# A change to a kernel

A Trainium2 kernel in raw Bass. Each change is traced through the code before it is run; then its result is given, and at the end why.

## The inputs

The reference program's inputs, by name, type and shape:

~~~text
x: float32 [8, 128, 256]
ctx_2048: float32 [8, 128, 256]
mask_Bx1x2048_fk1: float32 [8, 1, 256]
L0_attn_Wq: float32 [256, 2048]
L0_attn_Wk: float32 [256, 2048]
L0_attn_Wv: float32 [256, 4096]
L0_attn_Wo: float32 [4096, 256]
L0_attn_Wa: float32 [256, 16]
L0_attn_Wb: float32 [256, 16]
L0_attn_qcw: float32 [2048, 4]
L0_attn_qcb: float32 [2048]
L0_attn_kcw: float32 [2048, 4]
L0_attn_kcb: float32 [2048]
L0_attn_vcw: float32 [4096, 4]
L0_attn_vcb: float32 [4096]
L0_xattn_Wq: float32 [128, 128]
L0_xattn_bq: float32 [128]
L0_xattn_Wk: float32 [128, 128]
L0_xattn_bk: float32 [128]
L0_xattn_Wv: float32 [128, 128]
L0_xattn_bv: float32 [128]
L0_ffn_router_w: float32 [8, 256]
L0_ffn_shared_gate: float32 [176, 256]
L0_ffn_shared_up: float32 [176, 256]
L0_ffn_shared_down: float32 [256, 176]
L0_ffn_w_gate: float32 [8, 176, 256]
L0_ffn_w_up: float32 [8, 176, 256]
L0_ffn_w_down: float32 [8, 256, 176]
~~~

## The kernel

This version passes the check below. Parts that the changes do not touch are left out, as marked.

~~~python
from contextlib import ExitStack
import numpy as np
import concourse.bass as bass
from concourse import mybir
F32, F16, BF16 = mybir.dt.float32, mybir.dt.float16, mybir.dt.bfloat16
ACT = mybir.ActivationFunctionType
ALU = mybir.AluOpType
AX = mybir.AxisListType
P = 128
B, T, H = 8, 128, 256
CH = H // P
HK, DK, VE = 16, 128, 256
TAPS = 4
TILES = 2 + VE // P
G = 2
NB = B // G
TOK = NB * T
STEPS = HK * G
LOOPS = STEPS // 4 - 2
LEVELS = 7
XH, XD = 16, 8
NE, NI, NIH = 8, 176, 88
# ... lines 23 to 26 left out
UNITS = B * 8
LAG = 6
# ... lines 29 to 67 left out
def need(eng, sem, value):
    if isinstance(value, int) and value <= 0:
        return
    eng.wait_ge(sem, value)
# ... lines 72 to 79 left out
def build(nc, d, out):
    with ExitStack() as whole:
        def sem(name):
            return whole.enter_context(nc.semaphore(name))
        def sb(name, shape, dt, ctx=whole):
            return ctx.enter_context(nc.sbuf_tensor(name, shape, dt))
        psum = whole.enter_context(nc.psum_tensor("psum", [P, 8, 512], F32))
        bank = [psum[:, n, :] for n in range(4)]
        quad = psum[:, 4:8, :]
# ... lines 89 to 93 left out
        mv = sb("mv", [P, B, 2], F32)
        lnv = sb("lnv", [P, B], F32)
        rstd = sb("rstd", [P, B], F32)
        epsc = sb("epsc", [P, 1], F32)
        stackcol = sb("stackcol", [P, 4], F32)
        maskrow = sb("maskrow", [P, B, H], F32)
        maskcol = sb("maskcol", [P, B, 2], F32)
        wqs = sb("wqs", [P, 4, P], F32)
        wks = sb("wks", [P, 4, P], F32)
        wvt = sb("wvt", [P, P], F32)
        bvrow = sb("bvrow", [P, P], F32)
        bias5 = sb("bias5", [5, 2, 4, P], F16)
        mask5 = sb("mask5", [5, B, H], F16)
        kst = sb("kst", [P, B, 4, H], F16)
        vv = sb("vv", [P, B, 2, P], F32)
# ... lines 109 to 146 left out
        decay = lb("decay", [P, NB, 2, T], F32)
        lm = lb("lm", [P, 4, NB, 2, T], F32)
        ct = lb("ct", [P, 4, LEVELS, NB, T], F16)
        ux = lb("ux", [P, 2, NB, 2, T], F16)
        t1b = lb("t1b", [P, NB, T], F16)
        t1c = lb("t1c", [P, NB, T], F16)
        x0h = lb("x0h", [P, NB, T], F16)
        x0f = lb("x0f", [P, NB, T], F32)
        r16 = lb("r16", [P, NB, T], F16)
# ... lines 156 to 166 stand in the diff
            return sb(name, shape, dt, late)
        wgb = fb("wgb", [P, CH, NE, NI], BF16)
        wub = fb("wub", [P, CH, NE, NI], BF16)
        wdb = fb("wdb", [NIH, NE, 2, H], BF16)
        xm = fb("xm", [P, B, H], F32)
        qh = fb("qh", [P, 2, 2 * H], F16)
        qst = fb("qst", [P, 4, 2, H], F16)
        mx = fb("mx", [P, 2, 2, 4, 2], F32)
        mxs = fb("mxs", [P, 2, 2, 4, 2], F32)
        mrow = fb("mrow", [P, 2, 2, 2, 4, 32], F16)
        et = fb("et", [P, 4, 4, 2, H], F32)
        vz = fb("vz", [P, 2, 2, 4, 160], F32)
        oz = fb("oz", [P, 160], F32)
        lden = fb("lden", [P, H], F32)
        rden = fb("rden", [P, 2, H], F32)
        rmask = fb("rmask", [P, 2, H], F32)
        oadd = fb("oadd", [P, 2, H], F32)
        ft = fb("ft", [P, CH, B * T], F32)
        ftb = fb("ftb", [P, CH, B * T], BF16)
        sgt = fb("sgt", [P, CH, NI], F32)
        sut = fb("sut", [P, CH, NI], F32)
        sdt = fb("sdt", [NIH, 2, H], F32)
        rwt = fb("rwt", [P, CH, NE], F32)
        iota8 = fb("iota8", [P, NE], F32)
        logit = fb("logit", [P, B, NE], F32)
        expl = fb("expl", [P, B, NE], F32)
        nmax = fb("nmax", [P, B], F32)
        esum = fb("esum", [P, B], F32)
        ersum = fb("ersum", [P, B], F32)
        top = fb("top", [P, B, 8], F32)
        topi = fb("topi", [P, B, 8], mybir.dt.uint32)
        topf = fb("topf", [P, B, 8], F32)
        hot = fb("hot", [P, 2, B, NE], F32)
# ... lines 200 to 208 left out
        x_loaded, consts_loaded, xattn_loaded, experts_loaded, ffn_loaded, stored = [sem(n) for n in names]
        consts_cast, eps_set, tables_loaded = sem("consts_cast"), sem("eps_set"), sem("tables_loaded")
        stats_done, aggr_done, lnvar_done, rstd_done, xn_done = [sem(n) for n in ("stats_done", "aggr_done", "lnvar_done", "rstd_done", "xn_done")]
        xt_psum, xt_high, xt_low, xt_full = [sem(n) for n in ("xt_psum", "xt_high", "xt_low", "xt_full")]
        gate_psum, gate_step, gate_act, cum_psum, gates_done = [sem(n) for n in ("gate_psum", "gate_step", "gate_act", "cum_psum", "gates_done")]
        conv_scaled, conv_set = sem("conv_scaled"), sem("conv_set")
        w_loaded, w_split, w_high = sem("w_loaded"), sem("w_split"), sem("w_high")
        wo_loaded = [sem("wo_loaded0"), sem("wo_loaded1")]
        proj, biased, tapped, silu = [sem(n) for n in ("proj", "biased", "tapped", "silu")]
        squared, norm_psum, norm_sb, norm_ln, rc_done, part_step, rows_psum, rows_sb = [sem(n) for n in (
            "squared", "norm_psum", "norm_sb", "norm_ln", "rc_done", "part_step", "rows_psum", "rows_sb")]
        exponent, decayed, kq_psum, lm_done, masked = [sem(n) for n in ("exponent", "decayed", "kq_psum", "lm_done", "masked")]
        t1b_psum, t1b_sb, uxb_psum, uxb_sb = [sem(n) for n in ("t1b_psum", "t1b_sb", "uxb_psum", "uxb_sb")]
        t1c_psum, t1c_sb, uxc_psum, uxc_sb = [sem(n) for n in ("t1c_psum", "t1c_sb", "uxc_psum", "uxc_sb")]
        x0_full, res_psum, res_sb, y0_psum, y0_sb, y_psum, y_sb, out_psum, added = [sem(n) for n in (
# ... lines 224 to 231 stand in the diff
         e_psum, e_done, o_psum, den_ln, den_exp, den_masked, o_scaled, late_set, v_wide) = [sem(n) for n in x_names]
        (ft_psum, ft_sb, ftb_sb, lg_psum, lg_sb, lg_max, lg_exp, route, sh_psum, sh_sig, sh_h, eg_psum, eg_sig, eg_h, sd_psum, de_psum,
         acc_step) = [sem(n) for n in (
             "ft_psum", "ft_sb", "ftb_sb", "lg_psum", "lg_sb", "lg_max", "lg_exp", "route", "sh_psum", "sh_sig", "sh_h", "eg_psum",
             "eg_sig", "eg_h", "sd_psum", "de_psum", "acc_step")]
        ubank = [bank[0], bank[1]]
        ebank = [bank[2], bank[3]]
        bt, bx, ctk, cx = [quad[:, n, :] for n in range(4)]
        ybank = [cx, bt]
        rowsp = ebank[0].bitcast(BF16)[:, 0:P]
        normp = ebank[1][:, 0:2 * NB]
        pairs = [psum[:, 2 * n:2 * n + 2, :] for n in range(3)]
        avb, misc = psum[:, 6, :], psum[:, 7, :]
        order = []
        for n in range(UNITS + LAG):
            if n < UNITS:
# ... lines 248 to 258 left out
        def _(sp):
# ... lines 260 to 268 left out
            def load_w(h):
                hs_ = bass.ds(h * DK, DK)
                sp.dma_start(wraw[:, 0], d["L0_attn_Wk"].rearrange("(c p) n -> p c n", p=P)[:, :, hs_]).then_inc(w_loaded, 16)
                sp.dma_start(wraw[:, 1], d["L0_attn_Wq"].rearrange("(c p) n -> p c n", p=P)[:, :, hs_]).then_inc(w_loaded, 16)
                for v in range(2):
                    sp.dma_start(wraw[:, 2 + v], d["L0_attn_Wv"].rearrange("(c p) n -> p c n", p=P)[:, :, bass.ds(h * VE + v * P, P)]).then_inc(w_loaded, 16)
            def load_wo(h, ring):
                sp.dma_start(wo[:, ring], d["L0_attn_Wo"].rearrange("(v p) n -> p v n", p=P)[:, bass.ds(h * 2, 2), :]).then_inc(wo_loaded[ring], 16)
            def slot(k):
                a = k.at(2)
                if k.c % 2 == 0:
                    if k.i is None and k.c == -2:
# ... lines 281 to 283 left out
                    if nxt.valid():
                        need(sp, w_split, nxt.head)
                        load_w(nxt.head)
                        if nxt.c // 2 >= 2:
# ... lines 288 to 293 stand in the diff
            for dst, name in ((sgt, "shared_gate_t"), (sut, "shared_up_t"), (rwt, "router_t")):
                sp.dma_start(dst[:], d[name].rearrange("(c p) n -> p c n", p=P)).then_inc(ffn_loaded, 16)
            sp.dma_start(sdt[:], d["shared_down_t"].rearrange("(c p) n -> p c n", p=NIH)).then_inc(ffn_loaded, 16)
            sp.dma_start(iota8[:], d["iota8"]).then_inc(ffn_loaded, 16)
            for b in range(B):
                sp.wait_ge(result, b + 1)
                sp.dma_start(out_v[:, b, :], x1[:, b, :]).then_inc(stored, 16)
            sp.wait_ge(stored, 16 * B)
        @block.gpsimd
        def _(pool):
# ... lines 304 to 310 left out
            g.memset(epsc[:], EPS).then_inc(eps_set, 1)
            pool.wait_ge(consts_loaded, 16 * 7)
            g.tensor_copy(ident16[:], ident[:]).then_inc(consts_cast, 1)
# ... lines 314 to 321 stand in the diff
                if user is not None:
                    pool.wait_ge(proj, user.count(4, 8))
# ... lines 324 to 327 left out
                g.tensor_tensor(w, w, c64[:].to_broadcast([P, TILES * CH * P]), ALU.mult).then_inc(w_high, 1)
                pool.wait_ge(w_high, h * 2 + 1)
                g.tensor_tensor(wh, w, zero[:].to_broadcast([P, TILES * CH * P]), ALU.add).then_inc(w_high, 1)
                g.tensor_copy(cwh[:, ring, :, 0:TAPS], cw[:, h]).then_inc(conv_set, 1)
                g.tensor_copy(cwh[:, ring, :, TAPS], cb[:, h]).then_inc(conv_set, 1)
                pool.wait_ge(w_high, h * 2 + 2)
# ... lines 334 to 342 stand in the diff
                    if not st.valid():
                        return
                    pool.wait_ge(lm_done, st.count(2, 2))
                    need(pool, t1c_psum, st.at(-4).count(6, 6))
# ... lines 347 to 353 stand in the diff
                    g.tensor_tensor(parts[:, 0:12], rc[:], zero[:].to_broadcast([P, 12]), ALU.add).then_inc(part_step, 1)
                    pool.wait_ge(part_step, b0.count(4, 1))
                    g.tensor_tensor(rest[:], rc[:], parts[:, 0:12], ALU.subtract).then_inc(part_step, 1)
                    pool.wait_ge(part_step, b0.count(4, 2))
                    g.tensor_tensor(parts[:, 12:24], rest[:], zero[:].to_broadcast([P, 12]), ALU.add).then_inc(part_step, 1)
                    pool.wait_ge(part_step, b0.count(4, 3))
                    g.tensor_tensor(parts[:, 24:36], rest[:], parts[:, 12:24], ALU.subtract).then_inc(part_step, 1)
                if k.c % 2 == 0 and k.at(4).valid():
                    nxt = k.at(4)
# ... lines 363 to 368 stand in the diff
            pool.wait_ge(y_psum, STEPS * 2)
            pool.wait_ge(z_sb, STEPS * 2)
            pool.wait_ge(uxc_psum, STEPS * 6)
            pool.wait_ge(lm_done, STEPS * 2)
            pool.wait_ge(rows_psum, STEPS)
            pool.wait_ge(exponent, STEPS * 2)
# ... lines 375 to 388 stand in the diff
            def widen(b):
                pool.wait_ge(v_ready, 2 * b + 2)
                need(pool, o_psum, 4 * (b - 1))
                for st in range(2):
                    g.tensor_copy(vz[:, b % 2, st].rearrange("p r (g c) -> p r g c", c=40)[:, :, :, 0:XD],
                                  vv[:, b, st].rearrange("p (r g c) -> p r g c", r=4, c=XD)).then_inc(v_wide, 1)
            def split_max(h):
# ... lines 396 to 398 left out
                mr = mrow[:, h % 2].rearrange("p a g r n -> p (g r) a n")
                g.tensor_scalar(ms, m, -1.0 / WSCALE, None, ALU.mult).then_inc(max_scaled, 1)
# ... lines 401 to 403 left out
                g.tensor_tensor(mr[:, :, :, 25], ms, mr[:, :, :, 24], ALU.subtract).then_inc(max_split, 1)
            def weigh(b):
                pool.wait_ge(den_exp, b + 1)
                need(pool, o_scaled, b - 1)
                g.tensor_tensor(rmask[:, b % 2], rden[:, b % 2], maskrow[:, b], ALU.mult).then_inc(den_masked, 1)
            def add_x(b):
                pool.wait_ge(o_scaled, b + 1)
# ... lines 411 to 418 stand in the diff
                if h % 2 == 0:
                    if h // 2 + 2 < B:
# ... lines 421 to 423 left out
                    if h // 2 + 1 < B:
                        widen(h // 2 + 1)
# ... lines 426 to 442 stand in the diff
                act.wait_ge(xt_full, b + 1)
                s.activation(xth[:, :, b * T:(b + 1) * T], xt[:, :, b * T:(b + 1) * T], ACT.Copy).then_inc(xt_high, 1)
# ... lines 445 to 447 left out
            s.activation(ga[:], ga[:], ACT.Exp, scale=-1.0).then_inc(gate_act, 1)
            act.wait_ge(gate_act, 2)
            s.activation(ga[:], ga[:], ACT.Ln, bias=1.0).then_inc(gate_act, 1)
            def t1_copy(psum_sem, sb_sem, dst, src, st, upto):
                act.wait_ge(psum_sem, st.count(6, upto))
                s.activation(dst, src, ACT.Copy).then_inc(sb_sem, 1)
            def slot(k):
# ... lines 455 to 466 left out
                def bias(n):
                    if a.valid():
# ... lines 469 to 472 left out
                        s.activation(y[:, n], ubank[n % 2].rearrange("p (j t) -> p j t", j=NB), ACT.Identity,
                                     scale=cwh[:, (a.c // 2) % 2, n, TAPS - 1:TAPS],
                                     bias=cwh[:, (a.c // 2) % 2, n, TAPS:TAPS + 1]).then_inc(biased, 1)
# ... lines 476 to 494 left out
                def logs():
                    if b0.valid():
                        act.wait_ge(norm_sb, b0.count(1, 1))
                        s.activation(lnn[:], n2m[:], ACT.Ln).then_inc(norm_ln, 1)
                def rowcopy():
                    if b0.valid():
                        act.wait_ge(rows_psum, b0.count(1, 1))
                        s.activation(rows[:], rowsp, ACT.Copy).then_inc(rows_sb, 1)
                def kq_silu():
# ... lines 504 to 508 left out
                    s.activation(kq[:, r].rearrange("p j a t -> p a j t"), y[:, 0:2], ACT.Silu).then_inc(silu, 1)
                    act.wait_ge(silu, a.count(2, 1))
                    need(act, norm_psum, a.count(1, 0))
                    s.activation(sq[:], kq[:, r], ACT.Square).then_inc(squared, 1)
                def v_silu():
                    if not a.valid():
                        return
                    act.wait_ge(tapped, a.count(12, 12))
# ... lines 517 to 534 stand in the diff
                ccopy(5, 0)
                bcopy(2, 0)
                rowcopy()
                bias(1)
# ... lines 539 to 544 left out
                bias(2)
# ... lines 546 to 554 left out
                bias(3)
                k_split(3)
                ycopy(1)
# ... lines 558 to 564 stand in the diff
                s.activation(qh[:, h % 2], misc, ACT.Copy).then_inc(q_high, 1)
            def weights(n):
                gq, rp = n // 2, n % 2
                act.wait_ge(e_psum, n + 1)
                need(act, o_psum, gq - 3)
                s.activation(et[:, gq % 4, 2 * rp:2 * rp + 2].rearrange("p r a t -> p (r a t)"), pair_of("exp", n).rearrange("p r n -> p (r n)"),
                             ACT.Exp, scale=XD ** -0.5).then_inc(e_done, 1)
            def inverse(b):
                act.wait_ge(o_psum, 4 * b + 4)
                need(act, den_exp, b)
                s.activation(lden[:], avb[:, H:2 * H], ACT.Ln).then_inc(den_ln, 1)
# ... lines 576 to 594 stand in the diff
                s.activation(ft[:, :, cols], bank[b % 2][:, 0:H].rearrange("p (c t) -> p c t", c=CH), ACT.Copy).then_inc(ft_sb, 1)
                act.wait_ge(ft_sb, b + 1)
                s.activation(ftb[:, :, cols], ft[:, :, cols], ACT.Copy).then_inc(ftb_sb, 1)
            act.wait_ge(lg_max, 2)
            s.activation(expl[:], logit[:], ACT.Exp).then_inc(lg_exp, 1)
            for gr in range(G):
                for ih in range(2):
# ... lines 602 to 604 left out
                    s.activation(sigf[:, ih], quad[0:NIH, 0, :], ACT.Sigmoid).then_inc(sh_sig, 1)
                for n_ in range(NE * 2):
                    n = gr * NE * 2 + n_
# ... lines 608 to 633 stand in the diff
                v.tensor_tensor(xtl[:, :, cols], xt[:, :, cols], xth[:, :, cols], ALU.subtract).then_inc(xt_low, 1)
            dve.wait_ge(gate_psum, 1)
            v.tensor_copy(gz[:], bank[2][:, 0:B * 2 * HK]).then_inc(gate_step, 1)
# ... lines 637 to 640 left out
            v.tensor_copy(gcum[:].rearrange("p h b -> p b h"), bank[3][:, 0:B * HK].rearrange("p (b h) -> p b h", b=B)).then_inc(gates_done, 1)
            dve.wait_ge(gates_done, 1)
# ... lines 643 to 649 stand in the diff
                v.tensor_copy(biash, biasf).then_inc(bias_cast, 1)
                dve.wait_ge(mask_cast, 2)
                m5 = mask5[0:4].rearrange("p b n -> p (b n)")
                v.scalar_tensor_tensor(out=m5, in0=m5, scalar=stackcol[0:4, 3:4], in1=maskrow[0:4].rearrange("p b n -> p (b n)"), op0=ALU.mult, op1=ALU.add).then_inc(mask_ready, 1)
                dve.wait_ge(bias_cast, 1)
                v.tensor_copy(bias5[:], biash).then_inc(bias_cast, 1)
                dve.wait_ge(bias_cast, 2)
                v.scalar_tensor_tensor(out=bias5[0:4].rearrange("p k g n -> p (k g n)"), in0=biash[0:4].rearrange("p k g n -> p (k g n)"),
                                       scalar=stackcol[0:4, 2:3], in1=biasf[0:4].rearrange("p k g n -> p (k g n)"), op0=ALU.mult, op1=ALU.add).then_inc(bias_ready, 1)
            def slot(k):
# ... lines 660 to 715 left out
                def add_out(hf):
                    if c.valid():
                        dve.wait_ge(out_psum, c.count(2, hf + 1))
                        bs = slice(4 * c.group + 2 * hf, 4 * c.group + 2 * hf + 2)
                        need(dve, added, c.at(-1).count(2, hf + 1))
                        v.tensor_tensor(x1[:, bs], x1[:, bs], ctk.rearrange("p (j n) -> p j n", j=2), ALU.add).then_inc(added, 1)
# ... lines 722 to 726 left out
                def terms():
# ... lines 728 to 731 left out
                    bs = slice(4 * b0.group, 4 * b0.group + 4)
                    v.scalar_tensor_tensor(out=rc[:, 0:8].rearrange("p (a j) -> p a j", a=2), in0=lnn[:], scalar=-0.5,
# ... lines 734 to 751 stand in the diff
                level_b(0, 1)
                level_b(1, 0)
# ... lines 754 to 765 stand in the diff
                level_c(6, 0)
# ... lines 767 to 776 left out
                taps(3)
# ... lines 778 to 784 stand in the diff
                v.tensor_tensor(q, q, misc.bitcast(F16)[:, 0:2 * H], ALU.add).then_inc(q_full, 1)
            def q_stack_(h):
                dve.wait_ge(q_high, h + 1)
                need(dve, e_psum, 4 * (h - 3))
                v.scalar_tensor_tensor(out=qst[:, h % 4].rearrange("p g n -> p (g n)"), in0=qh[:, h % 2], scalar=stackcol[:, 0:1], in1=misc,
                                       op0=ALU.mult, op1=ALU.add).then_inc(q_stack, 1)
            def maxima(n):
                h, g2, rp = n // 4, n // 2 % 2, n % 2
                dve.wait_ge(max_psum, n + 1)
                need(dve, max_scaled, h - 1)
                v.tensor_reduce(mx[:, h % 2, g2, 2 * rp:2 * rp + 2].rearrange("p r a -> p (r a)"),
                                pair_of("max", n).rearrange("p r (a s) -> p (r a) s", a=2), AX.X, ALU.max).then_inc(max_done, 1)
            def scale_out(b):
                dve.wait_ge(den_masked, b + 1)
                dve.wait_ge(o_psum, 4 * b + 4)
# ... lines 800 to 817 stand in the diff
            dve.wait_ge(lg_psum, 1)
            dve.wait_ge(ffn_loaded, 80)
            v.tensor_copy(logit[:].rearrange("p b e -> p (b e)"), bank[2][:, 0:B * NE]).then_inc(lg_sb, 1)
# ... lines 821 to 825 left out
            v.tensor_reduce(esum[:], expl[:], AX.X, ALU.add).then_inc(route, 1)
# ... lines 827 to 829 left out
            v.tensor_tensor(expl[:], expl[:], ersum[:].unsqueeze(2).to_broadcast([P, B, NE]), ALU.mult).then_inc(route, 1)
# ... lines 831 to 876 left out
        def _(pe):
# ... lines 878 to 896 left out
            def slot(k):
# ... lines 898 to 1048 left out
                def y1(hf):
# ... lines 1050 to 1053 left out
                    for jj in range(2):
                        j = 2 * hf + jj
                        mm = t.matmul(ybank[hf][:, jj * P:(jj + 1) * P], r16[:, j], y0s[:, j], start=False, stop=True, skip_group_check=True)
                    mm.then_inc(y_psum, 1)
                def outp(hf):
# ... lines 1059 to 1061 left out
                    pe.wait_ge(z_sb, c.count(2, hf + 1))
                    if hf == 0:
                        pe.wait_ge(res_sb, c.count(2, 2))
                    else:
                        pe.wait_ge(added, c.count(2, 1))
                    for jj in range(2):
                        j = 2 * hf + jj
# ... lines 1069 to 1095 stand in the diff
                c_t1(4, 0)
                b_first(1)
# ... lines 1098 to 1143 left out
            pe.wait_ge(z_sb, STEPS * 2)
            pe.wait_ge(lm_done, STEPS * 2)
            pe.wait_ge(tapped, STEPS * 12)
# ... lines 1147 to 1167 stand in the diff
                pe.wait_ge(q_stack, h + 1)
                pair_free("max", n)
                for tt in range(2):
                    for rr in range(2):
                        ps = slice(32 * (2 * rp + rr), 32 * (2 * rp + rr) + 32)
                        mm = t.matmul(pair_of("max", n)[:, rr, tt * H:(tt + 1) * H], qst[ps, h % 4, g2, tt * P:(tt + 1) * P], kst[ps, b, gq, :], start=True, stop=True)
                mm.then_inc(max_psum, 1)
            def turn_max(h):
                pe.wait_ge(max_split, 2 * h + 2)
                need(pe, q_stack, min(h + 3, 2 * B))
                need(pe, q_full, h)
                for g2 in range(2):
                    for tt in range(2):
                        o = g2 * H + tt * P
                        mm = t.transpose(misc.bitcast(F16)[:, o:o + P], mrow[:, h % 2, tt, g2].rearrange("p r n -> p (r n)"), ident16[:])
                mm.then_inc(row_psum, 1)
            def energies(n):
                h, g2, rp = n // 4, n // 2 % 2, n % 2
                b, gq = h // 2, h % 2 * 2 + g2
                pe.wait_ge(q_full, h + 1)
                pair_free("exp", n)
                for st in range(2):
                    for rr in range(2):
# ... lines 1191 to 1228 stand in the diff
                pe.wait_ge(xn_done, 2 * B + b + 1)
                need(pe, ft_sb, b - 1)
                for c in range(CH):
                    mm = t.transpose(bank[b % 2][:, c * P:(c + 1) * P], xn[:, b, c * P:(c + 1) * P], ident[:])
                mm.then_inc(ft_psum, 1)
            for b in range(B):
                pe.wait_ge(ft_sb, b + 1)
                for c in range(CH):
                    mm = t.matmul(bank[2][:, b * NE:(b + 1) * NE], ft[:, c, b * T:(b + 1) * T], rwt[:, c, :], start=(c == 0), stop=(c == CH - 1))
# ... lines 1238 to 1284 left out
def kernel(**inputs):
# ... lines 1286 to 1304 left out
    bias = np.zeros((5, 2, 4, P), np.float32)
# ... lines 1306 to 1334 left out
~~~

## The check

Each version is built for the chip and then run in the instruction-level simulator with its race detector on. The run must end, and the outputs must be finite and agree with the reference within bounds. A version can fail by a data race, a semaphore race, a deadlock, NaN or inf, wrong values, a read of memory that it has not written, or a refusal by the build. The simulator fills memory that was never written with NaN and refuses most reads of bytes that still belong to an earlier tile. The race detector takes semaphore waits and drains, with what follows from them, as order. Queue order serves between TensorE's matmuls and transposes, except in the row-tile case below; on another engine it does not order a compute instruction's write after an earlier compute instruction's read, whatever the distance. It also counts as data races, when nothing orders them, two engines on one PSUM bank and 32-partition quadrant, reads included; two matmuls from different row tiles of one tiling mode into one bank and quadrant; and two Pool instructions in which different Q7 cores both read or both write the same 16 partitions, the cores being counted from each operand's start partition. A wait on an engine's compute instruction covers its earlier compute instructions. Most reads of SBUF or PSUM bytes last written under another tensor's name are refused, padding included.

## Change 1, to the kernel above

~~~diff
--- before.py
+++ after.py
@@ -156,11 +156,10 @@
         y0s = lb("y0s", [P, NB, T], F16)
         pt = lb("pt", [P, NB, T], F32)
         zz = lb("zz", [P, 2, NB, H], F32)
-        ctxs = ct[:, 2:4].rearrange("p r l j t -> p (r l j t)")[:, 0:2 * B * H].bitcast(F32).rearrange("p (b n) -> p b n", b=B)
-        kh = x0f[:].rearrange("p j t -> p (j t)").bitcast(F16).rearrange("p (h n) -> p h n", h=2)
-        zrow = zz[0:5].rearrange("p r j n -> p (r j n)")
-        biasf = zrow[:, 0:8 * P].rearrange("p (k g n) -> p k g n", k=2, g=4)
-        biash = zrow[:, 8 * P:12 * P].bitcast(F16).rearrange("p (k g n) -> p k g n", k=2, g=4)
+        ctxs = ct[:, 0:2].rearrange("p r l j t -> p (r l j t)")[:, 0:2 * B * H].bitcast(F32).rearrange("p (b n) -> p b n", b=B)
+        kh = y[:, 0].rearrange("p j t -> p (j t)").bitcast(F16).rearrange("p (h n) -> p h n", h=2)
+        biasf = y[0:5, 1:3].rearrange("p n j t -> p (n j t)").rearrange("p (k g n) -> p k g n", k=2, g=4)
+        biash = y[0:5, 3].rearrange("p j t -> p (j t)").bitcast(F16).rearrange("p (k g n) -> p k g n", k=2, g=4)
         loop.close()
         late = ExitStack()
         def fb(name, shape, dt):
@@ -224,8 +223,8 @@
             "x0_full", "res_psum", "res_sb", "y0_psum", "y0_sb", "y_psum", "y_sb", "out_psum", "added")]
         z_psum, z_sb = sem("z_psum"), sem("z_sb")
         xdone, result = sem("xdone"), sem("result")
-        kv_names = ("ctx_masked", "mask_cast", "mask_ready", "bias_cast", "bias_ready", "k_psum", "k_high", "k_stack", "v_psum", "v_ready")
-        ctx_masked, mask_cast, mask_ready, bias_cast, bias_ready, k_psum, k_high, k_stack, v_psum, v_ready = [sem(n) for n in kv_names]
+        kv_names = ("ctx_loaded", "bias_loaded", "ctx_masked", "mask_cast", "mask_ready", "bias_cast", "bias_ready", "k_psum", "k_high", "k_stack", "v_psum", "v_ready")
+        ctx_loaded, bias_loaded, ctx_masked, mask_cast, mask_ready, bias_cast, bias_ready, k_psum, k_high, k_stack, v_psum, v_ready = [sem(n) for n in kv_names]
         x_names = ("x_masked", "q_psum", "q_high", "q_stack", "max_psum", "max_done", "max_scaled", "max_split", "row_psum", "q_full",
                    "e_psum", "e_done", "o_psum", "den_ln", "den_exp", "den_masked", "o_scaled", "late_set", "v_wide")
         (x_masked, q_psum, q_high, q_stack, max_psum, max_done, max_scaled, max_split, row_psum, q_full,
@@ -288,6 +287,10 @@
                             sp.wait_ge(z_psum, nxt.at(-4).count(2, 4))
                         load_wo(nxt.head, (nxt.c // 2) % 2)
             slots(sp, slot)
+            sp.wait_ge(silu, STEPS * 2)
+            sp.dma_start(biasf, d["xbias"]).then_inc(bias_loaded, 16)
+            sp.wait_ge(t1c_psum, (STEPS - 2) * 6)
+            sp.dma_start(ctxs, d["ctx_2048"].rearrange("b p s -> p b s")).then_inc(ctx_loaded, 16)
             sp.wait_ge(added, STEPS * 2)
             sp.wait_ge(tapped, STEPS * 12)
             sp.wait_ge(xdone, B)
@@ -314,8 +317,8 @@
             g.tensor_copy(identb[:], ident[:]).then_inc(consts_cast, 1)
             g.tensor_scalar(ident64[:], ident[:], 64.0, None, ALU.mult).then_inc(consts_cast, 1)
             g.tensor_scalar(cw[:], cw[:], 1.0 / WSCALE, None, ALU.mult).then_inc(conv_scaled, 1)
-            for dst, src in ((ctxs, d["ctx_2048"].rearrange("b p s -> p b s")), (maskrow[:], d["mask_row"].partition_broadcast(P)),
-                             (wks[:], d["xk"]), (wvt[:], d["xv"]), (stackcol[:], d["stackcol"]), (biasf, d["xbias"]),
+            for dst, src in ((maskrow[:], d["mask_row"].partition_broadcast(P)),
+                             (wks[:], d["xk"]), (wvt[:], d["xv"]), (stackcol[:], d["stackcol"]),
                              (bvrow[:], d["bv_row"].partition_broadcast(P)), (maskcol[:], d["mask_col"]), (wqs[:], d["xq"])):
                 g.dma_start(dst, src).then_inc(xattn_loaded, 16)
             def split(h, ring, user):
@@ -334,9 +337,6 @@
                 g.tensor_tensor(wlo[:, ring].rearrange("p n c t -> p (n c t)"), w, wh, ALU.subtract).then_inc(w_split, 1)
             pool.wait_ge(conv_scaled, 3)
             split(0, 0, None)
-            pool.wait_ge(xattn_loaded, 16 * 9)
-            for b in range(B):
-                g.tensor_tensor(ctxs[:, b], ctxs[:, b], maskrow[:, b], ALU.mult).then_inc(ctx_masked, 1)
             def slot(k):
                 b, b0 = k, k.at(1)
                 def cut(st, levels_):
@@ -347,7 +347,14 @@
                     for l in levels_:
                         g.tensor_tensor(ct[:, st.c % 4, l], lm[:, st.c % 4, :, 0, :],
                                         levels[:, l, :].unsqueeze(1).to_broadcast([P, NB, T]), ALU.mult).then_inc(masked, 1)
+                def mask_ctx(half):
+                    if k.i is None and k.c == STEPS - 1:
+                        pool.wait_ge(ctx_loaded, 16)
+                        pool.wait_ge(xattn_loaded, 16 * 7)
+                        for bb in range(4 * half, 4 * half + 4):
+                            g.tensor_tensor(ctxs[:, bb], ctxs[:, bb], maskrow[:, bb], ALU.mult).then_inc(ctx_masked, 1)
                 cut(b, range(2, 4))
+                mask_ctx(0)
                 if b0.valid():
                     pool.wait_ge(rc_done, b0.count(2, 2))
                     need(pool, rows_psum, b0.count(1, 0))
@@ -363,6 +370,7 @@
                     first = k.i is None and k.c <= -2
                     split(nxt.head, (nxt.c // 2) % 2, None if first else nxt.at(-4))
                 cut(b, range(4, LEVELS))
+                mask_ctx(1)
                 cut(b0, range(0, 2))
             slots(pool, slot)
             pool.wait_ge(added, STEPS * 2)
@@ -375,14 +383,12 @@
             pool.wait_ge(squared, STEPS)
             pool.wait_ge(masked, STEPS * LEVELS)
             pool.wait_ge(w_split, HK)
-            g.dma_start(wgb[:], d["wg_t"].rearrange("(c p) e i -> p c e i", p=P)).then_inc(experts_loaded, 16)
-            g.dma_start(wub[:], d["wu_t"].rearrange("(c p) e i -> p c e i", p=P)).then_inc(experts_loaded, 16)
-            g.dma_start(wdb[:], d["wd_t"].rearrange("e (c p) h -> p e c h", p=NIH)).then_inc(experts_loaded, 16)
-            g.memset(mrow[:], 0.0).then_inc(late_set, 1)
-            g.memset(vz[:], 0.0).then_inc(late_set, 1)
-            g.memset(oz[:], 0.0).then_inc(late_set, 1)
-            pool.wait_ge(late_set, 3)
-            g.memset(oz[:].rearrange("p (g c) -> p g c", c=40)[:, :, 0:XD], 1.0).then_inc(late_set, 1)
+            pool.wait_ge(v_psum, B)
+            pool.wait_ge(k_stack, 2 * B)
+            def load_experts():
+                g.dma_start(wgb[:], d["wg_t"].rearrange("(c p) e i -> p c e i", p=P)).then_inc(experts_loaded, 16)
+                g.dma_start(wub[:], d["wu_t"].rearrange("(c p) e i -> p c e i", p=P)).then_inc(experts_loaded, 16)
+                g.dma_start(wdb[:], d["wd_t"].rearrange("e (c p) h -> p e c h", p=NIH)).then_inc(experts_loaded, 16)
             def mask_x(b):
                 pool.wait_ge(xn_done, B + b + 1)
                 g.tensor_tensor(xm[:, b], xn[:, b], maskrow[:, b], ALU.mult).then_inc(x_masked, 1)
@@ -411,8 +417,15 @@
                 g.tensor_tensor(x1[:, b], x1[:, b], oadd[:, b % 2], ALU.add).then_inc(xdone, 1)
             mask_x(0)
             mask_x(1)
+            g.memset(mrow[:], 0.0).then_inc(late_set, 1)
+            g.memset(vz[:], 0.0).then_inc(late_set, 1)
+            g.memset(oz[:], 0.0).then_inc(late_set, 1)
+            pool.wait_ge(late_set, 3)
+            g.memset(oz[:].rearrange("p (g c) -> p g c", c=40)[:, :, 0:XD], 1.0).then_inc(late_set, 1)
             widen(0)
             for h in range(2 * B):
+                if h == 3:
+                    load_experts()
                 if h >= 4 and h % 2 == 0:
                     weigh(h // 2 - 2)
                 split_max(h)
@@ -426,17 +439,17 @@
             for b in (B - 2, B - 1):
                 weigh(b)
                 add_x(b)
-        def norm_act(act, n):
-            act.wait_ge(aggr_done, B * (n + 1))
+        def norm_act(act, n, bs):
+            act.wait_ge(aggr_done, (0, B, B, 2 * B)[n] + bs.stop)
             if n == 0:
                 act.wait_ge(eps_set, 1)
-            nc.scalar.activation(lnv[:], mv[:, :, 1], ACT.Ln, bias=epsc[:, 0:1]).then_inc(lnvar_done, 1)
+            nc.scalar.activation(lnv[:, bs], mv[:, bs, 1], ACT.Ln, bias=epsc[:, 0:1]).then_inc(lnvar_done, 1)
             act.wait_ge(lnvar_done, n + 1)
-            nc.scalar.activation(rstd[:], lnv[:], ACT.Exp, scale=-0.5).then_inc(rstd_done, 1)
+            nc.scalar.activation(rstd[:, bs], lnv[:, bs], ACT.Exp, scale=-0.5).then_inc(rstd_done, 1)
         @block.scalar
         def _(act):
             s = nc.scalar
-            norm_act(act, 0)
+            norm_act(act, 0, slice(0, B))
             for b in range(B):
                 act.wait_ge(xt_psum, b + 1)
                 s.activation(xt[:, :, b * T:(b + 1) * T], bank[b % 2][:, 0:H].rearrange("p (c t) -> p c t", c=CH), ACT.Copy).then_inc(xt_full, 1)
@@ -517,18 +530,23 @@
                     need(act, z_psum, a.at(-2).count(2, 2))
                     s.activation(vt[:, a.c % 2], y[:, 2:4].rearrange("p a j t -> p a (j t)"), ACT.Silu).then_inc(silu, 1)
                 def k_split(n):
-                    if k.i is None and k.c in (-2, -1):
-                        bb = (k.c + 2) * 4 + n
+                    if k.i is None and k.c >= STEPS - 1:
+                        bb = (k.c - STEPS + 1) * 4 + n
                         for hh in range(2):
                             act.wait_ge(k_psum, 2 * bb + hh + 1)
                             need(act, k_stack, 2 * bb + hh - 1)
-                            s.activation(kh[:, hh], quad[:, 2 + hh, :], ACT.Copy).then_inc(k_high, 1)
+                            s.activation(kh[:, hh], bank[2 + hh], ACT.Copy).then_inc(k_high, 1)
+                def first_norm():
+                    if k.i is None and k.c == STEPS:
+                        s.preload_act_table_set("natural_log_exp_and_others")
+                        norm_act(act, 1, slice(0, NB))
                 zcopy(0)
                 ccopy(4, 0)
                 bcopy(1, 0)
                 logs()
                 ccopy(4, 1)
                 bias(0)
+                first_norm()
                 k_split(0)
                 bcopy(1, 1)
                 zcopy(1)
@@ -558,7 +576,7 @@
                 kq_silu()
                 v_silu()
             slots(act, slot)
-            norm_act(act, 1)
+            norm_act(act, 2, slice(NB, B))
             def q_split(h):
                 act.wait_ge(q_psum, h + 1)
                 need(act, q_stack, h - 1)
@@ -576,19 +594,18 @@
                 act.wait_ge(den_ln, b + 1)
                 need(act, den_masked, b - 1)
                 s.activation(rden[:, b % 2], lden[:], ACT.Exp, scale=-1.0).then_inc(den_exp, 1)
-            s.preload_act_table_set("natural_log_exp_and_others")
             q_split(0)
             q_split(1)
             for n in range(UNITS + LAG):
                 if n >= LAG:
                     weights(n - LAG)
-                if n % 4 == 3 and n // 4 + 2 < 2 * B:
-                    q_split(n // 4 + 2)
+                if n >= 4 and n % 4 == 0 and n // 4 + 1 < 2 * B:
+                    q_split(n // 4 + 1)
                 m = n - LAG - 10
                 if m >= 0 and m % 8 == 0:
                     inverse(m // 8)
             inverse(B - 1)
-            norm_act(act, 2)
+            norm_act(act, 3, slice(0, B))
             for b in range(B):
                 act.wait_ge(ft_psum, b + 1)
                 cols = slice(b * T, (b + 1) * T)
@@ -608,26 +625,30 @@
                     act.wait_ge(eg_psum, n + 1)
                     need(act, eg_h, n - 1)
                     s.activation(sig[:, n % 2], quad[0:NIH, 2 * (n % 2), :], ACT.Sigmoid).then_inc(eg_sig, 1)
-        def norm_dve(dve, n):
+        def moments(dve, n, bs):
             v = nc.vector
-            for b in range(B):
+            done = (0, B, B, 2 * B)[n]
+            for b in range(bs.start, bs.stop):
                 if n == 0:
                     dve.wait_ge(x_loaded, 16 * B)
-                elif n == 1:
-                    dve.wait_ge(added, STEPS * 2)
+                elif n < 3:
+                    dve.wait_ge(added, (STEPS - 2 + n) * 2)
                 else:
                     dve.wait_ge(xdone, b + 1)
                 v.bn_stats(stats[:, b], x1[:, b]).then_inc(stats_done, 1)
-            for b in range(B):
-                dve.wait_ge(stats_done, n * B + b + 1)
+            for b in range(bs.start, bs.stop):
+                dve.wait_ge(stats_done, done + b + 1)
                 v.bn_aggr(mv[:, b], stats[:, b]).then_inc(aggr_done, 1)
+        def normalize(dve, n, bs):
+            v = nc.vector
             dve.wait_ge(rstd_done, n + 1)
-            for b in range(B):
+            for b in range(bs.start, bs.stop):
                 v.tensor_scalar(xn[:, b], x1[:, b], mv[:, b, 0:1], rstd[:, b:b + 1], ALU.subtract, ALU.mult).then_inc(xn_done, 1)
         @block.vector
         def _(dve):
             v = nc.vector
-            norm_dve(dve, 0)
+            moments(dve, 0, slice(0, B))
+            normalize(dve, 0, slice(0, B))
             for b in range(B):
                 cols = slice(b * T, (b + 1) * T)
                 dve.wait_ge(xt_high, b + 1)
@@ -643,7 +664,8 @@
             dve.wait_ge(gate_step, 2)
             v.tensor_tensor(gcol[:].rearrange("p h b -> p b h"), gl[:, :, HK:], gcum[:].rearrange("p h b -> p b h"), ALU.subtract).then_inc(gates_done, 1)
             def prepare_rows():
-                dve.wait_ge(xattn_loaded, 16 * 9)
+                dve.wait_ge(xattn_loaded, 16 * 7)
+                dve.wait_ge(bias_loaded, 16)
                 v.memset(mask5[:], 1.0).then_inc(mask_cast, 1)
                 dve.wait_ge(mask_cast, 1)
                 v.tensor_copy(mask5[0:4], maskrow[0:4]).then_inc(mask_cast, 1)
@@ -734,18 +756,16 @@
                                            in1=gcum[:, b0.head, bs].unsqueeze(1).to_broadcast([P, 2, NB]), op0=ALU.mult, op1=ALU.add).then_inc(rc_done, 1)
                     v.scalar_tensor_tensor(out=rc[:, 8:12], in0=lnn[:, 0], scalar=-0.5, in1=gcol[:, b0.head, bs], op0=ALU.mult, op1=ALU.add).then_inc(rc_done, 1)
                 def kv_stack(n):
-                    if not (k.i is None and k.c in (-2, -1)):
-                        return
-                    bb = (k.c + 2) * 4 + n
-                    if bb == 0:
-                        prepare_rows()
+                    if not (k.i is None and k.c >= STEPS - 1):
+                        return
+                    bb = (k.c - STEPS + 1) * 4 + n
                     for hh in range(2):
                         dve.wait_ge(k_high, 2 * bb + hh + 1)
                         v.scalar_tensor_tensor(out=kst[:, bb, 2 * hh:2 * hh + 2].rearrange("p g n -> p (g n)"), in0=kh[:, hh], scalar=stackcol[:, 1:2],
-                                               in1=quad[:, 2 + hh, :], op0=ALU.mult, op1=ALU.add).then_inc(k_stack, 1)
+                                               in1=bank[2 + hh], op0=ALU.mult, op1=ALU.add).then_inc(k_stack, 1)
                     dve.wait_ge(v_psum, bb + 1)
                     for st in range(2):
-                        v.scalar_tensor_tensor(out=vv[:, bb, st], in0=bvrow[:], scalar=maskcol[:, bb, st:st + 1], in1=quad[:, 0, st * P:(st + 1) * P],
+                        v.scalar_tensor_tensor(out=vv[:, bb, st], in0=bvrow[:], scalar=maskcol[:, bb, st:st + 1], in1=bank[0][:, st * P:(st + 1) * P],
                                                op0=ALU.mult, op1=ALU.add).then_inc(v_ready, 1)
                 level_b(0, 0)
                 floor()
@@ -754,12 +774,18 @@
                 terms()
                 level_c(4, 0)
                 taps(0)
+                if k.i is None and k.c == STEPS - 2:
+                    prepare_rows()
+                if k.i is None and k.c == STEPS:
+                    moments(dve, 1, slice(0, NB))
                 kv_stack(0)
                 level_b(1, 1)
                 level_c(4, 1)
                 level_b(2, 0)
                 level_c(5, 0)
                 taps(1)
+                if k.i is None and k.c == STEPS:
+                    normalize(dve, 1, slice(0, NB))
                 kv_stack(1)
                 level_c(5, 1)
                 level_b(2, 1)
@@ -778,7 +804,7 @@
                 kv_stack(3)
                 add_out(1)
             slots(dve, slot)
-            norm_dve(dve, 1)
+            moments(dve, 2, slice(NB, B))
             def q_full_(h):
                 dve.wait_ge(row_psum, h + 1)
                 q = qst[:, h % 4].rearrange("p g n -> p (g n)")
@@ -800,18 +826,20 @@
                 need(dve, xdone, b - 1)
                 v.tensor_tensor(oadd[:, b % 2], avb[:, 0:H], rmask[:, b % 2], ALU.mult).then_inc(o_scaled, 1)
             q_stack_(0)
+            normalize(dve, 2, slice(NB, B))
             q_stack_(1)
             for n in range(UNITS + LAG + 12):
                 if n < UNITS:
                     maxima(n)
                 if n % 4 == 1 and 1 <= n // 4 <= 2 * B:
                     q_full_(n // 4 - 1)
-                if n % 4 == 3 and n // 4 + 2 < 2 * B:
-                    q_stack_(n // 4 + 2)
+                if n >= 4 and n % 4 == 0 and n // 4 + 1 < 2 * B:
+                    q_stack_(n // 4 + 1)
                 m = n - LAG - 11
                 if m >= 0 and m % 8 == 0 and m // 8 < B:
                     scale_out(m // 8)
-            norm_dve(dve, 2)
+            moments(dve, 3, slice(0, B))
+            normalize(dve, 3, slice(0, B))
             for b in range(B):
                 dve.wait_ge(xn_done, 2 * B + b + 1)
                 v.tensor_tensor(x1[:, b], x1[:, b], xn[:, b], ALU.add).then_inc(acc_step, 1)
@@ -1069,27 +1097,26 @@
                         mm = t.matmul(ctk[:, jj * H:(jj + 1) * H], pt[:, j], zz[:, c.c % 2, j], start=True, stop=True)
                     mm.then_inc(out_psum, 1)
                 def kv(n):
-                    if not (k.i is None and k.c in (-2, -1)):
-                        return
-                    bb = (k.c + 2) * 4 + n
+                    if not (k.i is None and k.c >= STEPS - 1):
+                        return
+                    bb = (k.c - STEPS + 1) * 4 + n
                     pe.wait_ge(ctx_masked, bb + 1)
                     if bb == 0:
                         pe.wait_ge(mask_ready, 1)
                         pe.wait_ge(bias_ready, 1)
+                        pe.wait_ge(lm_done, STEPS * 2)
+                        pe.wait_ge(z_sb, STEPS * 2 - 1)
                     for hh in range(2):
                         need(pe, k_stack, 2 * (bb - 1) + hh + 1)
                         for g2 in range(2):
-                            o = quad[:, 2 + hh, g2 * H:(g2 + 1) * H]
+                            o = bank[2 + hh][:, g2 * H:(g2 + 1) * H]
                             t.matmul(o, wks[:, 2 * hh + g2], ctxs[:, bb], start=True, stop=False)
                             mm = t.matmul(o, bias5[:, 1, 2 * hh + g2], mask5[:, bb], start=False, stop=True)
                         mm.then_inc(k_psum, 1)
                     need(pe, v_ready, 2 * bb)
                     for st in range(2):
-                        mm = t.matmul(quad[:, 0, st * P:(st + 1) * P], ctxs[:, bb, st * P:(st + 1) * P], wvt[:], start=True, stop=True)
+                        mm = t.matmul(bank[0][:, st * P:(st + 1) * P], ctxs[:, bb, st * P:(st + 1) * P], wvt[:], start=True, stop=True)
                     mm.then_inc(v_psum, 1)
-                if k.i is None and k.c == 0:
-                    pe.wait_ge(v_ready, 2 * B)
-                    pe.wait_ge(k_stack, 2 * B)
                 b_first(0)
                 z(0)
                 norms()
@@ -1147,21 +1174,24 @@
             pe.wait_ge(added, STEPS * 2)
             pe.wait_ge(y_sb, STEPS * 2)
             pe.wait_ge(uxb_sb, STEPS * 8)
+            pe.wait_ge(v_ready, 2 * B)
+            pe.wait_ge(k_stack, 2 * B)
             def pair_free(kind, n):
                 user = freed(kind, n)
                 if user is not None:
                     pe.wait_ge(max_done if user[0] == "max" else e_done, user[1] + 1)
-            def q_proj(h):
+            def q_proj(h, g2):
                 b, hh = h // 2, h % 2
-                pe.wait_ge(x_masked, b + 1)
-                need(pe, q_stack, h)
-                if h >= 3:
-                    pe.wait_ge(q_full, h - 2)
-                for g2 in range(2):
-                    o = misc[:, g2 * H:(g2 + 1) * H]
-                    t.matmul(o, wqs[:, 2 * hh + g2], xm[:, b], start=True, stop=False)
-                    mm = t.matmul(o, bias5[0:4, 0, 2 * hh + g2], mask5[0:4, b], start=False, stop=True)
-                mm.then_inc(q_psum, 1)
+                if g2 == 0:
+                    pe.wait_ge(x_masked, b + 1)
+                    need(pe, q_stack, h)
+                    if h >= 3:
+                        pe.wait_ge(q_full, h - 2)
+                o = misc[:, g2 * H:(g2 + 1) * H]
+                t.matmul(o, wqs[:, 2 * hh + g2], xm[:, b], start=True, stop=False)
+                mm = t.matmul(o, bias5[0:4, 0, 2 * hh + g2], mask5[0:4, b], start=False, stop=True)
+                if g2 == 1:
+                    mm.then_inc(q_psum, 1)
             def top_scores(n):
                 h, g2, rp = n // 4, n // 2 % 2, n % 2
                 b, gq = h // 2, h % 2 * 2 + g2
@@ -1191,38 +1221,41 @@
                         ps = slice(32 * (2 * rp + rr), 32 * (2 * rp + rr) + 32)
                         mm = t.matmul(pair_of("exp", n)[:, rr, st * H:(st + 1) * H], kst[ps, b, gq, st * P:(st + 1) * P], qst[ps, h % 4, g2, :], start=True, stop=True)
                 mm.then_inc(e_psum, 1)
-            def values(gn):
+            def values(gn, st):
                 b, gq = gn // 4, gn % 4
-                pe.wait_ge(e_done, 2 * gn + 2)
-                if gq == 0:
-                    pe.wait_ge(v_wide, 2 * b + 2)
-                    need(pe, o_scaled, b)
-                    need(pe, den_ln, b)
-                    if b == 0:
-                        pe.wait_ge(late_set, 4)
-                for st in range(2):
-                    for r in range(4):
-                        ps = slice(32 * r, 32 * r + 32)
-                        t.matmul(avb[ps, 0:H], vz[:, b % 2, st, r, 32 * gq:32 * gq + 32], et[:, gn % 4, r, st], start=(gq == 0 and st == 0), stop=False, skip_group_check=True)
-                    for r in range(4):
-                        ps = slice(32 * r, 32 * r + 32)
-                        mm = t.matmul(avb[ps, H:2 * H], oz[:, 32 * gq:32 * gq + 32], et[:, gn % 4, r, st], start=False, stop=(gq == 3 and st == 1), skip_group_check=True)
-                mm.then_inc(o_psum, 1)
-            q_proj(0)
-            q_proj(1)
-            for n in range(UNITS + LAG):
+                if st == 0:
+                    pe.wait_ge(e_done, 2 * gn + 2)
+                    if gq == 0:
+                        pe.wait_ge(v_wide, 2 * b + 2)
+                        need(pe, o_scaled, b)
+                        need(pe, den_ln, b)
+                        if b == 0:
+                            pe.wait_ge(late_set, 4)
+                for r in range(4):
+                    ps = slice(32 * r, 32 * r + 32)
+                    t.matmul(avb[ps, 0:H], vz[:, b % 2, st, r, 32 * gq:32 * gq + 32], et[:, gn % 4, r, st], start=(gq == 0 and st == 0), stop=False, skip_group_check=True)
+                for r in range(4):
+                    ps = slice(32 * r, 32 * r + 32)
+                    mm = t.matmul(avb[ps, H:2 * H], oz[:, 32 * gq:32 * gq + 32], et[:, gn % 4, r, st], start=False, stop=(gq == 3 and st == 1), skip_group_check=True)
+                if st == 1:
+                    mm.then_inc(o_psum, 1)
+            for h in range(2):
+                for g2 in range(2):
+                    q_proj(h, g2)
+            for n in range(UNITS + LAG + 3):
                 if n < UNITS:
                     top_scores(n)
-                if n >= LAG:
+                if LAG <= n < UNITS + LAG:
                     energies(n - LAG)
+                m = n - LAG - 3
+                if m >= 0:
+                    values(m // 2, m % 2)
                 if n % 4 == 1 and 1 <= n // 4 <= 2 * B:
                     turn_max(n // 4 - 1)
                 if n % 4 == 3 and n // 4 + 2 < 2 * B:
-                    q_proj(n // 4 + 2)
-                m = n - LAG - 3
-                if m >= 0 and m % 2 == 0:
-                    values(m // 2)
-            values(4 * B - 1)
+                    q_proj(n // 4 + 2, 0)
+                if n >= 4 and n % 4 == 0 and n // 4 + 1 < 2 * B:
+                    q_proj(n // 4 + 1, 1)
             pe.wait_ge(ffn_loaded, 80)
             pe.wait_ge(experts_loaded, 48)
             for b in range(B):
~~~

### Trace

1. Inventory, in diff order.
   - `ctxs` moves to `ct[:, 0:2]`; `kh`, `biasf`, `biash` move into `y`. New semaphores `ctx_loaded`, `bias_loaded`.
   - SP loads `biasf` and `ctxs` after its slots; Pool's load list drops to seven.
   - Pool: the context mask moves into slot STEPS-1 (`mask_ctx`), new waits on `v_psum` and `k_stack`, expert loads at h == 3, memsets after `mask_x`.
   - Act: `norm_act` takes slices; `k_split` moves to slots 31 and 32, banks 2/3; `first_norm`; table preload; `q_split` at n % 4 == 0.
   - DVE: `moments`/`normalize` split; `prepare_rows` in slot 30; `kv_stack` on banks 0, 2, 3; `q_stack_` at n % 4 == 0.
   - PE: `kv` in slots 31 and 32; `q_proj` and `values` cut in halves; `values` now stands ahead of `turn_max`.

2. Views. `ctxs` needs 8*256 fp32 = 4096 fp16 elements. One `ct` ring is 7*4*128 = 3584, so it covers ring 0 and level 0 of ring 1. The last steps there are 28 and 29. SP waits `t1c_psum` >= 30*6 = 180, which is step 29's last t1c product, the same release that `cut` uses for a ring. Steps 30 and 31 use rings 2 and 3. No overlap remains.

3. `y`. Does anything still read it? SP waits `silu` >= 64 before writing `biasf`; DVE waits `bias_loaded` before writing `biash`; Act writes `kh` only after `k_psum`, behind PE's `mask_ready`, behind that same DVE wait. The chain orders all three. Sizes: 1024 fp32, 1024 fp16 and 2*512 fp16 fit `y[1:3]`, `y[3]`, `y[0]` if `y` is fp32; its declaration is left out.

4. Load counts. The seven remaining loads are maskrow, wks, wvt, stackcol, bvrow, maskcol, wqs; both waits say 16*7. PE gets wks, wvt and wqs through `ctx_masked`. Agreed.

5. PSUM for kv. Banks 2/3: PE waits `lm_done` >= 64. Bank 0: `z_sb` >= 63, the first z half of step 31. Reuse waits `k_stack` and `v_ready`. The lines of `z` and the places of the `kv(n)` calls are left out, so their order against the c work cannot be traced. After the slots PE waits `v_ready` 16 and `k_stack` 16 before the pairs reuse the banks.

6. Norm counts. `aggr_done`: 8, then 8+4 = 12, 16, 24. `stats_done` for n=1 waits 9..12, n=2 13..16, n=3 17..24. `added` for n=1 is 31*2 = 62, group 0's last add; for n=2 it is 64. `rstd_done` is 1..4. `mask_x(b)` waits 9+b, and 2B+b+1 later still means the final norm. In slot 32 Act's `first_norm` needs `moments`, which DVE issues before `kv_stack(0)`; no cycle there.

7. Pool tail. `late_set` 3 is still awaited before the ones are written and before `widen` and `split_max`. `xm` is written after all of Pool's waits, now including `v_psum` 8 and `k_stack` 16, which release `ctxs`, `kh` and `biash`. The expert loads come later on the same queue and PE waits 48. Closed.

8. Halved `q_proj`. At n=3 half 0 of h=2, at n=4 half 1; `q_split(2)` and `q_stack_(2)` also run at n=4. `turn_max(0)` at n=5 waits `q_stack` >= 3, met by n=4. `top_scores(8)` needs `q_stack` 3. At n=7, h=3 needs `q_full` 1, produced at DVE n=5. The bank `misc` is never shared with a transpose between the two halves, since turn_max stands at n%4 == 1. Closed.

9. Halved `values`. m = n-9 runs 0..63, so the last call is `values(31, 1)` at n=72. `e_done` 2gn+2 at n=2gn+9 follows energies through 2gn+3. The `o_psum` totals are unchanged.

10. Does placing `values` ahead of `turn_max` block anything? Take PE n=17. It issues `top_scores(17)`, `energies(11)`, then m = 8: `values(4, 0)`. Here b = 1 and gq = 0, so `need(pe, o_scaled, b)` waits for `o_scaled` >= 1. Only after that comes `turn_max(17 // 4 - 1)` = `turn_max(3)`, which makes `row_psum` 4.

11. Who raises `o_scaled` to 1? Only `scale_out(0)` on DVE, at m = n - LAG - 11 = n - 17 = 0, so n = 17. In that same DVE iteration the order is `maxima(17)`, then `if n % 4 == 1 ...: q_full_(n // 4 - 1)` = `q_full_(3)`, then `q_stack_` (not at 17), then `scale_out(0)`. `q_full_(3)` begins with `dve.wait_ge(row_psum, 4)`.

12. Can `row_psum` reach 4 by another way? `turn_max(h)` increments once, on its last transpose. h = 0, 1, 2 run at PE n = 5, 9, 13, giving 3; the fourth is `turn_max(3)`, behind `values(4, 0)` on PE. The queue blocks at a wait, so PE waits on DVE's `scale_out(0)` and DVE waits on PE's `turn_max(3)`. Before the change turn_max preceded values in iteration 17, and `row_psum` 4 came first.

13. Is iteration 17 reached? Act's `inverse(0)` at n=16 needs `o_psum` 4, from `values(3, 1)` at PE n = 16, which has passed; `den_ln` 1 follows. Pool's `weigh(0)` at h=4 follows `split_max` 0..3; `split_max(3)` needs maxima through 15. Those are met. Nothing on other engines touches `o_scaled` or `row_psum`.

14. Weighing. Steps 2 to 9 show no race in the printed lines. The cycle of steps 10 to 12 holds on every schedule, at n = 17 of the attention loop. The forecast is that the run stops there with PE at `o_scaled` >= 1 and DVE at `row_psum` >= 4.

Verdict before the run: it deadlocks (chance of passing: 3 in 100).

### Result

The version deadlocked.

~~~text
DeadlockException: Deadlock detected!
simulate(): machine quiescent with 6 timeline(s) still parked — deadlock:
  Core 0: PE waits for DVE, DVE waits for PE.
  The program has branches, so an instruction said to be still to come may never run.
  Core 0: PE is stuck at I-8668 (EventSemaphore, just before kernel.py:1236): o_scaled (Sem196) is 0 and must be >= 1. DVE I-4175 (TensorTensor, kernel.py:827) would add 1, but comes 2 instructions after I-4172, where DVE is stuck; 7 more instructions would add to it.
  Core 0: DVE is stuck at I-4172 (TensorTensor, kernel.py:811): row_psum (Sem188) is 3 and must be >= 4. PE I-8683 (Matmult, kernel.py:1212) would add 1, but comes 13 instructions after I-8668, where PE is stuck; 12 more instructions would add to it.
  Core 0: SP is stuck at I-168 (DMACopy, kernel.py:298): xdone (Sem166) is 0 and must be >= 8. PL I-734 (TensorTensor, kernel.py:417) would add 1, but comes 5 instructions after I-725, where PL is stuck; 7 more instructions would add to it.
  Core 0: ACT is stuck at I-2093 (EventSemaphore, just before kernel.py:588): e_psum (Sem190) is 12 and must be >= 13. PE I-8695 (Matmult, kernel.py:1222) would add 1, but comes 23 instructions after I-8668, where PE is stuck; 51 more instructions would add to it.
  Core 0: PL is stuck at I-725 (EventSemaphore, just before kernel.py:406): max_done (Sem185) is 18 and must be >= 20. DVE I-4178 (TensorReduce, kernel.py:821) would add 1, but comes 4 instructions after I-4172, where DVE is stuck; 45 more instructions would add to it.
~~~

## Trying a fix

Steps 10 to 12 found this fault. PE's `o_scaled` 0 against 1 is `values(4, 0)`, placed ahead of `turn_max(3)`; DVE's `row_psum` 3 against 4 is `q_full_(3)`, ahead of `scale_out(0)`. The repair tried here issues `turn_max` before `values` within an iteration, as before the change.

~~~diff
--- before.py
+++ after.py
@@ -1248,9 +1248,9 @@
                 if LAG <= n < UNITS + LAG:
                     energies(n - LAG)
+                if n % 4 == 1 and 1 <= n // 4 <= 2 * B:
+                    turn_max(n // 4 - 1)
                 m = n - LAG - 3
                 if m >= 0:
                     values(m // 2, m % 2)
-                if n % 4 == 1 and 1 <= n // 4 <= 2 * B:
-                    turn_max(n // 4 - 1)
                 if n % 4 == 3 and n // 4 + 2 < 2 * B:
                     q_proj(n // 4 + 2, 0)
~~~

At n = 17 `turn_max(3)` now raises `row_psum` to 4, DVE passes `q_full_(3)` and `scale_out(0)` frees `values(4, 0)`; the same holds every eight iterations, up to n = 65. `turn_max(3)` needs Pool past `widen(2)`, whose `o_psum` 4 comes at n = 16. Counts and halves stay. The remaining risk is a later race or value fault that the deadlock hid, since this run ended before the expert part. Chance of passing: 88 in 100.

The patched version passed the check.

The run confirms that the order of `turn_max` and `values` was the fault and that nothing later in the kernel fails the check; the patched version was not run on a chip. It cures the fault and keeps both halves of `values`. It gives up having a half of `values` between `energies` and `turn_max` at n % 4 == 1. By the printed code, calling `scale_out` before `q_full_` on DVE would also break this cycle; that version was not run.

## Why change 1 failed

The rule comes from the message and the code: each engine stops at an unmet wait, and here each missing increment stood behind the other engine's stop. Before the change, the PE loop had `turn_max` ahead of `values`, which protected this pair of waits.

A chip would hang too: the Trainium skill's page on debugging hangs names unsatisfiable semaphore waits as a cause, and its TensorE page lets only LDWEIGHTS move ahead (not run).

The trace in hindsight. Steps 10 to 12 decided it, and the message repeats both waits. Parked Act (`e_psum` 12 of 13) fits energies through 11, and parked Pool (`max_done` 18 of 20) fits maxima through 17.

Step 13 has a false phrase: "Nothing on other engines touches `o_scaled` or `row_psum`". Pool waits on `o_scaled` in `weigh` and `add_x`; what holds is that no engine but DVE raises `o_scaled` and none but PE raises `row_psum`. The cycle stands.

Steps 3 and 5 lean on left-out lines: the declaration of `y`, the body of `z`, the calls of `kv(n)`. The deadlocked run showed that those slots did not block. The patched version leaves them as the change made them and passed, so the check found neither a race nor wrong values there.

To carry over. When a block on an in-order queue moves ahead of another, take each wait in the moved block, find the engine and loop trip that satisfies it, and check whether that engine first waits, directly or through other engines, for something the overtaken block produces.
